# A change to a kernel

A Trainium2 kernel in raw Bass for eight cores. Each change is traced through the code before it is run; then its result is given, and at the end why.

## The inputs

From the reference program:

~~~python
kernel_name = 'mk_xattn_ffn_d1_seqx_r4_cef4a8'
~~~

The reference program's inputs, by name, type and shape, before any split over the cores:

~~~text
x: float32 [16, 256, 512]
ctx_2048: float32 [16, 256, 512]
L0_xattn_Wq: float32 [256, 256]
L0_xattn_bq: float32 [256]
L0_xattn_Wk: float32 [256, 256]
L0_xattn_bk: float32 [256]
L0_xattn_Wv: float32 [256, 256]
L0_xattn_bv: float32 [256]
L0_xattn_Wo: float32 [256, 256]
L0_xattn_bo: float32 [256]
L0_ffn_A: float32 [8, 64, 512]
L0_ffn_B: float32 [8, 512, 64]
L0_ffn_Wr: float32 [8, 512]
L0_ffn_br: float32 [8]
~~~

## The kernel

This version passes the check below. Parts that the changes do not touch are left out, as marked.

~~~python
from contextlib import ExitStack
import concourse.bass as bass
from concourse import mybir
F32 = mybir.dt.float32
F32R = mybir.dt.float32r
ALU = mybir.AluOpType
ACT = mybir.ActivationFunctionType
X_AXIS = mybir.AxisListType.X
P = 128
CORES = 8
ALL_BATCHES, C, T = 16, 256, 512
BATCHES = ALL_BATCHES // CORES
HEADS, KC = 16, 16
SCALE = float(KC) ** -0.5
E, R, D = 8, 64, 512
EPS = 1e-5
CH = C // P
DCH = D // P
QUADS = HEADS // 4
PIECES = T // P
STEPS = QUADS * PIECES
LAG = 6
UNITS = 4 * STEPS
S1_BANKS = 3
S2_BANKS = 3
TURN_EVERY = UNITS // QUADS
WARM_UPS = 3
WARM_ROWS, WARM_HIDDEN = 6, 3
PAIRS = HEADS // 2
HALF = P // 2
PARTS = 3
SPARE = 3
NORM = 14
QUAD_NORM = [0, 3, 7, 10]
ROUTE = 10
BLOCKS = T // 32
V_ROW = 3 * (KC + 1) + 32
BANK_TURNS = {
    "side": [("q1", 0), ("k1", 1), ("v0", 1), ("v1", 1), ("out0", 0), ("out1", 0), ("x_turn0", 0), ("x_turn1", 0),
             ("hidden0", 0), ("hidden_turn1", 0), ("y1", 0)],
# ... lines 41 to 47 left out
PROJECTIONS = [["k0", "q0", "k1", "q1"], ["k0", "k1", "q0", "q1"]]
STEPS_ALL = BATCHES * STEPS
PE_AT = {
# ... lines 51 to 57 left out
ACT_AT = {
    "value_first": (1, 0), "k0": (2, 2), "xn": [(1, 1), (1, 2)], "k1": (3, 2), "q0": (4, 3), "q1": (5, 2),
    "split_router": (5, 3), "value_second": [(7, 4), (14, 0)], "split_a": [(9, 0), (10, 0)],
    "split_b": [(20, 1), (21, 1)], "x_turn": [(29, 0), (30, 0)], "logits": (32, 1), "logit_exp": (32, 3),
    "hidden_turn": [(34, 0), (35, 0)],
}
DVE_AT = {
    "residual": [(25, 2), (27, 0)], "statistics2": [(25, 3), (27, 1)], "aggregate2": [(26, 1), (27, 3)],
    "x_turn": [(29, 1), (30, 1)], "route_start": (32, 1), "route_choice": (32, 2), "gate": (32, 3),
    "gate_hidden": [(33, 0), (34, 0)], "hidden_turn": [(34, 1), (35, 1)], "result0": (38, 0),
    "turn": [(4 * n + 10, 1) for n in range(BATCHES * QUADS - 1)],
    "normalise": [(11, 1), (15, 1), (19, 1), (23, 1), (27, 2), (31, 1), (35, 1)],
    "turn_back": {(16, 3): 1, (24, 1): 3, (33, 0): 5},
}
def s1_slot(unit):
    return unit + max(0, (unit - 2) // TURN_EVERY)
def turn_slot(n):
    return TURN_EVERY * (n + 1) + 2 + n
LAST_STEPS = STEPS_ALL + 1
LAST_UNITS = 4 * (LAST_STEPS - LAG)
def s2_places():
    places, free, last = [], [], {}
    for unit in range(BATCHES * UNITS):
        bank = unit % S2_BANKS if unit < LAST_UNITS else (unit - LAST_UNITS) % (S2_BANKS + 1)
        places.append(bank)
        free.append(last.get(bank))
        last[bank] = unit
    return places, free
S2_PLACE, S2_FREE = s2_places()
def stand_alone(eng, sem):
    eng.sem_inc(sem, 1)
def xattn_experts(nc, x, ctx_in, wq_t, wk_t, wv_t, wo_t, bq, bk, bv, bo, a_t, b_t, wr_t, br, out):
    with ExitStack() as stack:
        def sb(name, shape, dt=F32):
            return stack.enter_context(nc.sbuf_tensor(name, shape, dt))
        def bank(name):
            return stack.enter_context(nc.psum_tensor(name, [P, 512], F32))
        def sem(name):
            return stack.enter_context(nc.semaphore(name))
        def split(name, shape):
            return sb(f"{name}_hi", shape, F32R), sb(f"{name}_lo", shape, F32R)
# ... lines 99 to 126 left out
        max_rows = sb("max_rows", [4 * PIECES, 2, P], F32R)
        probs = sb("probs", [P, 2, 4, T])
        v_plain = sb("v_plain", [P, PIECES, C])
        v_ones = sb("v_ones", [P, QUADS, PIECES, V_ROW])
        turned = sb("turned", [P, BLOCKS, 32])
        inv_sum = sb("inv_sum", [P, BLOCKS, 1])
        normed = sb("normed", [P, BLOCKS, 32])
        heads = [sb(f"heads{c}", [P, T]) for c in range(CH)]
        x2 = [part[:, :, :].bitcast(F32) for part in (q_hi, k_hi)]
        xn2 = hidden = sb("row_tiles", [P, CH, T])
# ... lines 137 to 163 left out
        pv_bank = bank("pv_bank")
# ... lines 165 to 180 left out
        ident_set = sem("ident_set")
        passed = sem("passed")
# ... lines 183 to 195 left out
        exp_done = sem("exp_done")
        pv_done = sem("pv_done")
        norm_done = sem("norm_done")
        qk_ready = sem("qk_ready")
        qk_hi_done = sem("qk_hi_done")
        qk_raw_done = sem("qk_raw_done")
        qk_lo_done = sem("qk_lo_done")
# ... lines 203 to 208 left out
        out_ready = sem("out_ready")
# ... lines 210 to 230 left out
        xn2_done = sem("xn2_done")
        route_done = sem("route_done")
        exp_logit_done = sem("exp_logit_done")
        def quad_v(q):
            return v_ones[:, q, :, 0:4 * (KC + 1)].rearrange("p s (i k) -> p s i k", k=KC + 1)
        x_view = x.rearrange("b (c p) t -> b p c t", p=P)
        ctx_view = ctx_in.rearrange("b (c p) t -> b p c t", p=P)
        out_view = out.rearrange("b (c p) t -> b p c t", p=P)
        a_raw, b_raw = [ctx[0], xn[0]], [ctx[1], xn[1]]
        later_loads = [(wo[:, :, :], wo_t), (bo_sb[:, :], bo), (wr_raw[:, :, :], wr_t), (br_sb[:, :], br)]
        def projected(name, batch):
            return batch * 4 + PROJECTIONS[batch].index(name) + 1
        block = stack.enter_context(nc.Block())
        @block.sync
        def _(sp):
            def load_x(b):
                for c in range(CH):
                    sp.dma_start(xn[b][:, c, :], x_view[b, :, c, :]).then_inc(x_in[b][c], 16)
            def load_ctx(b):
                sp.dma_start(ctx[b][:, :, :], ctx_view[b, :, :, :]).then_inc(ctx_in_sem[b], 16)
# ... lines 251 to 265 left out
            def stack_max(n):
                b, q = n // QUADS, n % QUADS
                for m, done in enumerate((max_hi_done, max_lo_done)):
                    sp.wait_ge(done, n + 1)
                    to = q_stack[b][SPARE + 32 * m:P:HALF, 2 * q:2 * q + 2, :]
                    sp.dma_start(to.bitcast(F32), max_rows[:, m, :].bitcast(F32)).then_inc(max_rows_in[q], 16)
            def store(b, t):
                sp.wait_ge(y_done, b * 2 + (t + 1))
                stand_alone(sp, passed)
                sp.dma_start(out_view[b, :, t, :], y_out[:, t, :]).then_inc(out_stored[t], 16)
            def load_bias(to, bias, done):
                for side, half in enumerate(bias.rearrange("(m a) c -> a m c", a=2)[a] for a in range(2)):
                    sp.dma_start(to[HALF * side:HALF * side + HALF, :], half).then_inc(done, 16)
            load_x(0)
            load_ctx(0)
            sp.dma_start(wk_raw[:, :, :], wk_t).then_inc(first_weights_in[0], 16)
            sp.dma_start(wq_raw[:, :, :], wq_t).then_inc(first_weights_in[1], 16)
            load_bias(bk_sb, bk, bk_in)
            load_bias(bq_sb, bq, bq_in)
            sp.dma_start(wv[:, :, :], wv_t).then_inc(first_weights_in[2], 16)
            load_x(1)
            sp.dma_start(bv_sb[:, :], bv.partition_broadcast(P)).then_inc(bv_in, 16)
            def load_later_weights():
                for to, src in later_loads:
                    sp.dma_start(to, src).then_inc(later_weights_in, 16)
                sp.wait_ge(qk_ready, projected("q1", 0))
                sp.wait_ge(v_ready, 2)
                for half in range(2):
                    sp.dma_start(a_raw[half][:, :, :], a_t[:, 2 * half:2 * half + 2, :]).then_inc(a_in, 16)
            def load_b():
                sp.wait_ge(qk_ready, projected("q1", 1))
                sp.wait_ge(v_ready, 4)
                for half in range(2):
                    sp.dma_start(b_raw[half][:, :, :], b_t[:, 2 * half:2 * half + 2, :]).then_inc(b_in, 16)
            def load_x_again(b):
                for c in range(CH):
                    sp.wait_ge(stack_in[c], 2 * 96)
                sp.dma_start(x2[b], x_view[b, :, :, :]).then_inc(x_again_in[b], 16)
            stack_chunk(0, 0)
            load_ctx(1)
# ... lines 306 to 310 left out
            stack_max(1)
            for b in range(BATCHES):
                load_x_again(b)
            stack_max(2)
            load_b()
            for n in range(3, BATCHES * QUADS):
                stack_max(n)
            for b in range(BATCHES):
                for t in range(CH):
                    store(b, t)
            for t in range(CH):
                sp.wait_ge(out_stored[t], 16 * BATCHES)
        @block.gpsimd
        def _(pool):
            nc.gpsimd.memset(ident[:, :], 0.0).then_inc(ident_set, 1)
            nc.gpsimd.memset(v_ones[:, :, :, :], 0.0).then_inc(ident_set, 1)
            for e in range(E):
                last = nc.gpsimd.memset(rank[:, :, e:e + 1], float(E - e))
            last.then_inc(ident_set, 1)
            nc.gpsimd.memset(minus_half[:, :], -0.5).then_inc(ident_set, 1)
            pool.wait_ge(ident_set, 4)
            nc.gpsimd.affine_select(out=ident[:, :], in_=ident[:, :], compare_op=ALU.not_equal, fill=1.0, base=0,
                                    pattern=[[-1, P]], channel_multiplier=1).then_inc(ident_set, 1)
            for q in range(QUADS):
                last = nc.gpsimd.memset(quad_v(q)[:, :, :, KC:KC + 1], 1.0)
            last.then_inc(ident_set, 1)
            pool.wait_ge(ident_set, 6)
            def bias_v(b, q):
                pool.wait_ge(v_plain_done, b * 2 + 2)
                if b == 0 and q == 0:
                    pool.wait_ge(bv_in, 16)
                if b * STEPS + (4 * q + 4 - STEPS) > 0:
                    pool.wait_ge(pv_done, b * STEPS + (4 * q + 4 - STEPS))
                stand_alone(pool, passed)
                bias = bv_sb[:, 64 * q:64 * q + 64].rearrange("p (i k) -> p i k", k=KC)
                nc.gpsimd.tensor_tensor(
                    quad_v(q)[:, :, :, 0:KC], v_plain[:, :, 64 * q:64 * q + 64].rearrange("p s (i k) -> p s i k", k=KC),
                    bias.unsqueeze(1).to_broadcast([P, PIECES, 4, KC]), ALU.add).then_inc(v_ones_done, 1)
            def second_low(n):
                name = PROJECTIONS[1][n]
                hi, lo, c = *{"k": (k_hi, k_lo), "q": (q_hi, q_lo)}[name[0]], int(name[1])
                pool.wait_ge(qk_raw_done, n + 1)
                stand_alone(pool, passed)
                nc.gpsimd.tensor_tensor(lo[:, c, :], second_qk[n], hi[:, c, :], ALU.subtract).then_inc(qk_lo_done, 1)
            def normalise(batch, q):
                pool.wait_ge(norm_done, batch * NORM + (QUAD_NORM[q] + 2))
                stand_alone(pool, passed)
                half = slice(KC * (q % 2), KC * (q % 2) + KC)
                nc.gpsimd.tensor_tensor(normed[:, :, half], turned[:, :, 0:KC],
                                        inv_sum[:, :, :].to_broadcast([P, BLOCKS, KC]), ALU.mult).then_inc(norm_done, 1)
            def layernorm2(batch, c):
                pool.wait_ge(rstd2_done, batch * 2 + (c + 1))
                nc.gpsimd.tensor_scalar(xn2[:, c, :], x2[batch][:, c, :], mean_var2[:, c, 0:1], rstd2[:, c:c + 1],
                                        ALU.subtract, ALU.mult).then_inc(xn2_done, 1)
            def split_router():
                pool.wait_ge(weights_hi_done, 1)
                nc.gpsimd.tensor_tensor(wr_parts[1][:, :, :], wr_raw[:, :, :], wr_parts[0][:, :, :],
                                        ALU.subtract).then_inc(weights_lo_done, 1)
            def split_half(parts, raw, half, n):
                rows = slice(2 * half, 2 * half + 2)
                pool.wait_ge(weights_hi_done, n + 1)
                nc.gpsimd.tensor_tensor(parts[1][:, rows, :], raw[half][:, :, :], parts[0][:, rows, :],
                                        ALU.subtract).then_inc(weights_lo_done, 1)
            def root(b, stats, mean_var, var_eps, rstd, stats_sem, need, var_sem, var_count, rstd_sem):
                pool.wait_ge(stats_sem, need)
                stand_alone(pool, passed)
                nc.gpsimd.tensor_scalar(var_eps, mean_var, EPS, None, ALU.add).then_inc(var_sem, 1)
                pool.wait_ge(var_sem, var_count)
                nc.gpsimd.tensor_tensor(rstd, var_eps, minus_half[:, 0:rstd.shape[1]],
                                        ALU.pow).then_inc(rstd_sem, 1)
            def root1(batch):
                root(batch, stats1, mean_var1[:, :, 1], var_eps1[:, :], rstd1[:, :], stats1_done,
                     batch * 4 + 4, var1_done, batch + 1, rstd1_done)
            def set_shift1():
                nc.gpsimd.tensor_scalar(minus_mean1[:, :], mean_var1[:, :, 0], -1.0, None, ALU.mult).then_inc(shift1_done, 1)
                pool.wait_ge(rstd1_done, 2)
                pool.wait_ge(shift1_done, 1)
                nc.gpsimd.tensor_tensor(shift1[:, :], minus_mean1[:, :], rstd1[:, :], ALU.mult).then_inc(shift1_done, 1)
            nc.gpsimd.memset(q_stack[0][:, 4:8, :].bitcast(F32), 0.0).then_inc(q_stack_set[1], 1)
            root1(0)
            def root2(b, c):
                root(b, stats2, mean_var2[:, c:c + 1, 1], var_eps2[:, c:c + 1], rstd2[:, c:c + 1],
                     stats2_done, b * 4 + 2 * c + 2, var2_done, b * 2 + c + 1, rstd2_done)
# ... lines 394 to 400 left out
            for half in range(2):
                split_half(a_parts, a_raw, half, 1 + half)
            for q in range(2):
                normalise(0, q)
            for q in range(2):
                bias_v(1, q)
            normalise(0, 2)
            for half in range(2):
                split_half(b_parts, b_raw, half, 3 + half)
            bias_v(1, 2)
            normalise(0, 3)
            bias_v(1, 3)
            for c in range(CH):
                root2(0, c)
                layernorm2(0, c)
            normalise(1, 0)
            for c in range(CH):
                root2(1, c)
        @block.scalar
        def _(act):
            def exps(batch, step, i):
                act.wait_ge(s2_ready, batch * UNITS + (4 * step + i + 1))
                if i == 0:
                    if batch * STEPS + (step - 1) > 0:
                        act.wait_ge(pv_done, batch * STEPS + (step - 1))
                nc.scalar.activation(probs[:, step % 2, i ^ 1, :], s2_bank[S2_PLACE[batch * UNITS + 4 * step + i]][:, :], ACT.Exp,
                                     scale=SCALE).then_inc(exp_done, 1)
            def high_part(batch, name):
# ... lines 429 to 431 left out
                if batch > 0:
                    act.wait_ge(stack_in[chunk], batch * 96)
                nc.scalar.activation(hi[:, chunk, :], bank_of[name, batch][:, :], ACT.Identity,
                                     bias=bias[:, chunk:chunk + 1]).then_inc(qk_hi_done, 1)
# ... lines 436 to 438 left out
            def v_out(batch, half):
                act.wait_ge(v_ready, batch * 2 + (half + 1))
                if batch * 4 > 0:
                    act.wait_ge(v_ones_done, batch * 4)
                nc.scalar.copy(v_plain[:, 2 * half:2 * half + 2, :].rearrange("p s c -> p (s c)"),
                               bank_of[f"v{half}", batch][:, :]).then_inc(v_plain_done, 1)
            def max_high(n):
                act.wait_ge(max_turned, n + 1)
                if n:
                    act.wait_ge(max_rows_in[(n - 1) % QUADS], 32 * ((n - 1) // QUADS + 1))
                nc.scalar.copy(max_rows[:, 0, :], bank_of[f"max{n}", 0][0:4 * PIECES, 0:P]).then_inc(max_hi_done, 1)
            def x_turn(batch, t):
                act.wait_ge(x_turned, batch * 2 + (t + 1))
                if batch * 2 > 0:
                    act.wait_ge(y_ready, batch * 2)
                nc.scalar.copy(xn2_t_parts[0][:, t, :, :].rearrange("p d r -> p (d r)"),
                               bank_of[f"x_turn{t}", batch][:, :]).then_inc(xn2_t_hi_done, 1)
            def hidden_turn(batch, t):
                act.wait_ge(hidden_turned, batch * 2 + (t + 1))
                act.wait_ge(hidden_ready, batch * 2 + 2)
                nc.scalar.copy(hidden_t_parts[0][:, t, :, :].rearrange("p d r -> p (d r)"),
                               bank_of[f"hidden_turn{t}", batch][:, :]).then_inc(hidden_t_hi_done, 1)
            def layernorm1(c):
                act.wait_ge(shift1_done, 2)
                nc.scalar.activation(xn[1][:, c, :], xn[1][:, c, :], ACT.Identity, bias=shift1[:, c:c + 1],
                                     scale=rstd1[:, c:c + 1]).then_inc(xn_done, 1)
            def pair_heads(to, raw, kc):
                nc.scalar.copy(to[:, kc, :].rearrange("p (c a m) -> p c a m", c=CH, a=2),
                               raw[:, kc, :].rearrange("p (c m a) -> p c a m", c=CH, a=2)).then_inc(weights_paired, 1)
            def fill_rows(to, value, done):
                wide = to.shape[1] * T
                act.wait_ge(ident_set, 4)
                nc.scalar.activation(to.rearrange("p h t -> p (h t)"), minus_half[:, 0:1].to_broadcast([P, wide]),
                                     ACT.Copy, bias=value, scale=0.0).then_inc(done, 1)
            def split_router():
                act.wait_ge(later_weights_in, 16 * len(later_loads))
                nc.scalar.copy(wr_parts[0][:, :, :], wr_raw[:, :, :]).then_inc(weights_hi_done, 1)
            def split_half(parts, raw, half, loaded):
                act.wait_ge(loaded, 32)
                nc.scalar.copy(parts[0][:, 2 * half:2 * half + 2, :], raw[half][:, :, :]).then_inc(weights_hi_done, 1)
            def logits_out(batch):
                act.wait_ge(logits_ready, batch + 1)
                if batch > 0:
                    act.wait_ge(logit_turned, batch)
                nc.scalar.activation(logits_t[:, :], bank_of["logits", batch][0:E, 0:CH * P], ACT.Identity,
                                     bias=br_sb[:, 0:1]).then_inc(logits_t_done, 1)
            def logit_exp(batch):
                act.wait_ge(route_done, batch * ROUTE + 3)
                nc.scalar.activation(exp_logit[:, :, :], below_top[:, :, :], ACT.Exp).then_inc(exp_logit_done, 1)
            def step(g):
                for i in range(5):
# ... lines 490 to 507 left out
                        x_turn(0, ACT_AT["x_turn"].index(at))
                    if g % QUADS == 0 and 0 < g <= STEPS_ALL and i == 2:
                        max_high(g // QUADS - 1)
                    if at == ACT_AT["logits"]:
                        logits_out(0)
                    if at == ACT_AT["logit_exp"]:
                        logit_exp(0)
# ... lines 515 to 519 left out
            for n, (to, raw) in enumerate(((wk, wk_raw), (wq, wq_raw))):
                act.wait_ge(first_weights_in[n], 16)
                for kc in range(CH):
                    pair_heads(to, raw, kc)
# ... lines 524 to 541 left out
        def _(dve):
            def set_keys(c):
                nc.vector.memset(k_stack[0][:, 4 * c:4 * c + 4, :].bitcast(F32), 1.0).then_inc(k_stack_set[c], 1)
            def row_max(batch, q, piece, i):
                unit = batch * UNITS + 16 * q + 4 * piece + i
                dve.wait_ge(s1_ready, unit + 1)
                nc.vector.tensor_reduce(neg_max[:, q, i % 2, PIECES * (i // 2) + piece:PIECES * (i // 2) + piece + 1],
                                        s1_bank[s1_slot(unit) % S1_BANKS][:, :], X_AXIS, ALU.max,
                                        negate=True).then_inc(max_done, 1)
            def max_low(n):
                dve.wait_ge(max_hi_done, n + 1)
                nc.vector.tensor_tensor(max_rows[:, 1, :], bank_of[f"max{n}", 0][0:4 * PIECES, 0:P], max_rows[:, 0, :],
                                        ALU.subtract).then_inc(max_lo_done, 1)
            def low_part(name):
                chunk = int(name[1])
                hi, lo, bias = {"k": (k_hi, k_lo, bk_sb), "q": (q_hi, q_lo, bq_sb)}[name[0]]
                dve.wait_ge(qk_hi_done, projected(name, 0))
                nc.vector.scalar_tensor_tensor(
                    out=lo[:, chunk, :], in0=bank_of[name, 0][:, :], scalar=bias[:, chunk:chunk + 1],
                    in1=hi[:, chunk, :], op0=ALU.add, op1=ALU.subtract).then_inc(qk_lo_done, 1)
            def turn_quad(batch, q):
                first = batch * NORM + QUAD_NORM[q]
                if first > 0:
                    dve.wait_ge(norm_done, first)
                dve.wait_ge(pv_done, batch * STEPS + (4 * q + 4))
                nc.vector.transpose(turned[:, :, :].rearrange("p n k -> p (n k)"),
                                    pv_bank[:, :]).then_inc(norm_done, 1)
            def normalise(batch, q):
                first = batch * NORM + QUAD_NORM[q]
                dve.wait_ge(norm_done, first + 1)
                nc.vector.reciprocal(inv_sum[:, :, :], turned[:, :, KC:KC + 1]).then_inc(norm_done, 1)
                if batch == 0 or q == 0:
                    return
                dve.wait_ge(norm_done, first + 2)
                half = slice(KC * (q % 2), KC * (q % 2) + KC)
                nc.vector.tensor_tensor(normed[:, :, half], turned[:, :, 0:KC],
                                        inv_sum[:, :, :].to_broadcast([P, BLOCKS, KC]),
                                        ALU.mult).then_inc(norm_done, 1)
            def turn_back(batch, q):
                dve.wait_ge(norm_done, batch * NORM + (QUAD_NORM[q] + 3))
                if batch > 0:
                    dve.wait_ge(out_ready, batch * 2)
                nc.vector.transpose(heads[q // 2][:, :], normed[:, :, :].rearrange("p n k -> p (n k)")).then_inc(norm_done, 1)
            def turned_low(batch, parts, name, t, need_sem, need, done):
                dve.wait_ge(need_sem, need)
                hi, lo = (part[:, t, :, :].rearrange("p d r -> p (d r)") for part in parts)
                nc.vector.tensor_tensor(lo, bank_of[f"{name}{t}", batch][:, :], hi, ALU.subtract).then_inc(done, 1)
            def statistics(c, source, stats, done):
                nc.vector.bn_stats(stats[:, c, :], source[:, c, :]).then_inc(done, 1)
            def mean_variance(batch, c, stats, mean_var, done, need):
                dve.wait_ge(done, batch * 4 + need)
                stand_alone(dve, passed)
                nc.vector.bn_aggr(mean_var[:, c, :], stats[:, c, :]).then_inc(done, 1)
            def scale_rows(c, to, source, mean_var, rstd, done):
                nc.vector.tensor_scalar(to[:, c, :], source[:, c, :], mean_var[:, c, 0:1], rstd[:, c:c + 1],
                                        ALU.subtract, ALU.mult).then_inc(done, 1)
            def statistics1(batch, c):
                dve.wait_ge(x_in[batch][c], 16)
                statistics(c, xn[batch], stats1, stats1_done)
            def layernorm1(c):
                dve.wait_ge(rstd1_done, 1)
                scale_rows(c, xn[0], xn[0], mean_var1, rstd1, xn_done)
            def residual(batch, c):
                dve.wait_ge(out_ready, batch * 2 + (c + 1))
                dve.wait_ge(later_weights_in, 16 * len(later_loads))
                dve.wait_ge(x_again_in[batch], 16)
                nc.vector.scalar_tensor_tensor(
                    out=x2[batch][:, c, :], in0=bank_of[f"out{c}", batch][:, :], scalar=bo_sb[:, c:c + 1],
                    in1=x2[batch][:, c, :], op0=ALU.add, op1=ALU.add).then_inc(x2_done, 1)
            def statistics2(batch, c):
                dve.wait_ge(x2_done, batch * 2 + (c + 1))
                statistics(c, x2[batch], stats2, stats2_done)
            def layernorm2(batch, c):
                dve.wait_ge(rstd2_done, batch * 2 + (c + 1))
                scale_rows(c, xn2, x2[batch], mean_var2, rstd2, xn2_done)
# ... lines 617 to 654 left out
            def gate_hidden(batch, t):
                dve.wait_ge(route_done, batch * ROUTE + ROUTE)
                dve.wait_ge(hidden_ready, batch * 2 + (t + 1))
                nc.vector.tensor_tensor(
                    hidden[:, t, :].rearrange("p (e r) -> p e r", e=E),
                    bank_of[f"hidden{t}", batch][:, :].rearrange("p (e r) -> p e r", e=E),
                    gate[:, t, :].unsqueeze(2).to_broadcast([P, E, R]), ALU.mult).then_inc(hidden_done, 1)
            def result(batch, t):
                dve.wait_ge(y_ready, batch * 2 + (t + 1))
                if batch > 0:
                    dve.wait_ge(out_stored[t], batch * 16)
                nc.vector.tensor_tensor(y_out[:, t, :], bank_of[f"y{t}", batch][:, :], x2[batch][:, t, :],
                                        ALU.add).then_inc(y_done, 1)
            def step(g):
                for i in range(4):
                    at = (g, i)
                    if g < STEPS_ALL:
                        row_max(g // STEPS, g % STEPS // PIECES, g % PIECES, i)
                    if g % QUADS == 0 and 0 < g <= STEPS_ALL and i == 2:
                        max_low(g // QUADS - 1)
                    if at in DVE_AT["normalise"]:
                        n = DVE_AT["normalise"].index(at)
                        normalise(n // QUADS, n % QUADS)
                    if at in DVE_AT["turn_back"]:
                        n = DVE_AT["turn_back"][at]
                        turn_back(n // QUADS, n % QUADS)
                    if at in DVE_AT["residual"]:
                        residual(0, DVE_AT["residual"].index(at))
                    if at in DVE_AT["statistics2"]:
# ... lines 684 to 700 left out
                        turned_low(0, hidden_t_parts, "hidden_turn", t, hidden_t_hi_done, t + 1, hidden_t_lo_done)
                    if at == DVE_AT["result0"]:
                        result(0, 0)
                    if at in DVE_AT["turn"]:
                        n = DVE_AT["turn"].index(at)
                        turn_quad(n // QUADS, n % QUADS)
            def finish():
                turn_quad(1, 3)
                normalise(1, 3)
                turn_back(1, 3)
                for c in range(CH):
                    residual(1, c)
                    statistics2(1, c)
                    mean_variance(1, c, stats2, mean_var2, stats2_done, 2 * c + 1)
                for c in range(CH):
                    layernorm2(1, c)
                result(0, 1)
                for t in range(CH):
                    turned_low(1, xn2_t_parts, "x_turn", t, xn2_t_hi_done, t + 3, xn2_t_lo_done)
                route_start(1)
                route_choice(1)
                route_gate(1)
                for t in range(CH):
                    gate_hidden(1, t)
                for t in range(CH):
                    turned_low(1, hidden_t_parts, "hidden_turn", t, hidden_t_hi_done, t + 3, hidden_t_lo_done)
                for t in range(CH):
                    result(1, t)
# ... lines 729 to 748 left out
        def _(pe):
            def operands(batch, s, i):
                q, piece = s // PIECES, s % PIECES
                rows, pair = slice(HALF * (i % 2), HALF * (i % 2) + HALF), 2 * q + i // 2
                return q_stack[batch][rows, pair, :], k_stack[batch][rows, pair, :], slice(P * piece, P * piece + P)
            def wait_for_slot(slot):
                last = slot - S1_BANKS
                turns = max(0, (last - 1) // (TURN_EVERY + 1))
                if turns and last == turn_slot(turns - 1):
                    pe.wait_ge(max_lo_done, turns)
                elif last >= 0:
                    pe.wait_ge(max_done, last - turns + 1)
# ... lines 761 to 770 left out
            def scores_less_max(batch, s, i):
# ... lines 772 to 780 left out
                elif S2_PLACE[unit] == S2_BANKS:
                    pe.wait_ge(max_lo_done, BATCHES * QUADS)
                nc.tensor.matmul(s2_bank[S2_PLACE[unit]][:, :], keys[:, rows], queries,
                                 start=True, stop=True).then_inc(s2_ready, 1)
            def probs_times_v(batch, s):
                q, piece = s // PIECES, s % PIECES
                if piece == 0:
                    pe.wait_ge(v_ones_done, batch * 4 + (q + 1))
                    last = QUAD_NORM[q - 1] if q else QUAD_NORM[QUADS - 1] - NORM
                    if batch * NORM + (last + 1) > 0:
                        pe.wait_ge(norm_done, batch * NORM + (last + 1))
                pe.wait_ge(exp_done, batch * UNITS + (4 * s + 4))
                for i in range(4):
                    last = nc.tensor.matmul(pv_bank[32 * i:32 * i + 32, :], v_ones[:, q, piece, (KC + 1) * i:(KC + 1) * i + 32],
                                            probs[:, s % 2, i, :], start=piece == 0, stop=piece == PIECES - 1)
                last.then_inc(pv_done, 1)
            bank_free = {
                ("v0", 0): (qk_lo_done, 1), ("v1", 0): (qk_lo_done, 2), ("k0", 1): (qk_lo_done, 3),
# ... lines 799 to 813 left out
            def wait_for_bank(name, batch):
                if (name, batch) in bank_free:
                    pe.wait_ge(*bank_free[name, batch])
            def products(chunks):
                return [(part, other, chunk) for part, other in ((0, 0), (0, 1), (1, 0)) for chunk in range(chunks)]
            def project(name, batch, weights, source, c, kc):
                last = nc.tensor.matmul(bank_of[name, batch][:, :], weights[:, kc, P * c:P * c + P],
                                        source[batch][:, kc, :], start=kc == 0, stop=kc == CH - 1)
                if kc == CH - 1:
                    last.then_inc(qk_ready, 1)
            def keep_warm(n):
                for _ in range(n):
                    nc.tensor.matmul(pv_bank[:, :], b_parts[0][:, 0, 0:P], a_parts[0][:, 0, :], start=True, stop=True)
            def key(batch, c, kc):
                if kc == 0:
                    wait_for_bank(f"k{c}", batch)
                    pe.wait_ge(ctx_in_sem[batch], 16)
                if batch == 0:
                    pe.wait_ge(weights_paired, kc + 1)
                project(f"k{c}", batch, wk, ctx, c, kc)
            def query(batch, c, kc):
                if kc == 0:
                    wait_for_bank(f"q{c}", batch)
                    pe.wait_ge(xn_done, batch * 2 + 2)
                if batch == 0:
                    pe.wait_ge(weights_paired, CH + kc + 1)
                project(f"q{c}", batch, wq, xn, c, kc)
# ... lines 841 to 851 left out
            def output(batch, c, kc):
                if kc == 0:
                    wait_for_bank(f"out{c}", batch)
                    pe.wait_ge(later_weights_in, 16 * len(later_loads))
                pe.wait_ge(norm_done, batch * NORM + (QUAD_NORM[2 * kc + 1] + 4))
                last = nc.tensor.matmul(bank_of[f"out{c}", batch][:, :], wo[:, kc, P * c:P * c + P],
                                        heads[kc][:, :], start=kc == 0, stop=kc == 1)
                if kc == 1:
                    last.then_inc(out_ready, 1)
            def turn_max(n):
                if n < BATCHES * QUADS - 1:
# ... lines 863 to 869 left out
            def turn_x(batch, t):
                wait_for_bank(f"x_turn{t}", batch)
                pe.wait_ge(xn2_done, batch * 2 + (t + 1))
                for d in range(DCH):
                    last = nc.tensor.transpose(bank_of[f"x_turn{t}", batch][:, P * d:P * d + P],
                                               xn2[:, t, P * d:P * d + P], ident[:, :])
                last.then_inc(x_turned, 1)
# ... lines 877 to 882 left out
                    last = nc.tensor.matmul(bank_of["logits", batch][0:E, 0:CH * P], wr_parts[w_part][:, d, :],
                                            xn2_t_parts[part][:, :, d, :], start=n == 0, stop=n == 11)
                last.then_inc(logits_ready, 1)
            def turn_logits(batch):
                wait_for_bank("logit_turn", batch)
                pe.wait_ge(logits_t_done, batch + 1)
                stand_alone(pe, passed)
                for t in range(CH):
                    last = nc.tensor.transpose(bank_of["logit_turn", batch][:, E * t:E * t + E],
                                               logits_t[:, P * t:P * t + P], ident[0:E, 0:E])
                last.then_inc(logit_turned, 1)
# ... lines 894 to 906 left out
            def turn_hidden(batch, t):
                wait_for_bank(f"hidden_turn{t}", batch)
                pe.wait_ge(hidden_done, batch * 2 + (t + 1))
                for d in range(DCH):
                    last = nc.tensor.transpose(bank_of[f"hidden_turn{t}", batch][:, P * d:P * d + P],
                                               hidden[:, t, P * d:P * d + P], ident[:, :])
                last.then_inc(hidden_turned, 1)
            def expert_out(batch, t, unit):
                if unit == 0:
                    wait_for_bank(f"y{t}", batch)
                    pe.wait_ge(weights_lo_done, 5)
                    pe.wait_ge(hidden_t_hi_done, batch * 2 + (t + 1))
                for n in range(2 * unit, 2 * unit + 2):
                    if n == 2 * DCH:
                        pe.wait_ge(hidden_t_lo_done, batch * 2 + (t + 1))
                    part, b_part, d = products(DCH)[n]
                    last = nc.tensor.matmul(bank_of[f"y{t}", batch][:, :], hidden_t_parts[part][:, t, d, :],
                                            b_parts[b_part][:, d, :], start=n == 0, stop=n == 11)
                if unit == 5:
                    last.then_inc(y_ready, 1)
# ... lines 927 to 970 left out
            def finish():
                for c in range(CH):
                    output(1, c, 0)
                for unit in range(2):
                    expert_out(0, 1, unit)
                for c in range(CH):
                    output(1, c, 1)
                for unit in range(2, 6):
                    expert_out(0, 1, unit)
                keep_warm(WARM_ROWS)
                for t in range(CH):
                    turn_x(1, t)
                for unit in range(3):
                    expert_in(1, 0, unit)
                router(1)
                expert_in(1, 0, 3)
                turn_logits(1)
                for unit in range(4):
                    expert_in(1, 1, unit)
                keep_warm(WARM_HIDDEN)
                turn_hidden(1, 0)
                expert_out(1, 0, 0)
                turn_hidden(1, 1)
                for unit in range(1, 6):
                    expert_out(1, 0, unit)
                for unit in range(6):
                    expert_out(1, 1, unit)
            pe.wait_ge(ident_set, 6)
            for _ in range(WARM_UPS):
                nc.tensor.matmul(pv_bank[:, :], ident[:, :], v_ones[:, :, :, :].rearrange("p q s v -> p (q s v)")[:, 0:T],
                                 start=True, stop=True)
# ... lines 1002 to 1011 left out
def kernel(**inputs):
# ... lines 1013 to 1017 left out
    def columns(w):
        return w.reshape(w.shape[0], -1, P).transpose(2, 1, 0)
    def by_chunk(w):
        return w.reshape(CH, HEADS // CH, KC, -1).transpose(0, 2, 1, 3).reshape(HEADS * KC, -1)
    def chunks(v):
        return v.reshape(CH, P).transpose(1, 0)
# ... lines 1024 to 1041 left out
    args = [nc.dram_tensor(name, v.shape, mybir.dt.from_np(v.dtype), kind="ExternalInput").ap()
            for name, v in in_maps[0].items()]
    args.append(nc.dram_tensor("out_dram", (BATCHES, C, T), F32, kind="ExternalOutput").ap())
# ... lines 1045 to 1048 left out
~~~

## The check

Each version is built for the chip and then run in the instruction-level simulator with its race detector on. The run must end, and the outputs must be finite and agree with the reference within bounds. A version can fail by a data race, a semaphore race, a deadlock, NaN or inf, wrong values, a read of memory that it has not written, or a refusal by the build. The simulator fills memory that was never written with NaN and refuses most reads of bytes that still belong to an earlier tile. The race detector takes semaphore waits and drains, with what follows from them, as order. Queue order serves between TensorE's matmuls and transposes, except in the row-tile case below; on another engine it does not order a compute instruction's write after an earlier compute instruction's read, whatever the distance. It also counts as data races, when nothing orders them, two engines on one PSUM bank and 32-partition quadrant, reads included; two matmuls from different row tiles of one tiling mode into one bank and quadrant; and two Pool instructions in which different Q7 cores both read or both write the same 16 partitions, the cores being counted from each operand's start partition. A wait on an engine's compute instruction covers its earlier compute instructions. Most reads of SBUF or PSUM bytes last written under another tensor's name are refused, padding included.

## Change 1, to the kernel above

~~~diff
--- before.py
+++ after.py
@@ -30,11 +30,10 @@
 HALF = P // 2
 PARTS = 3
 SPARE = 3
-NORM = 14
-QUAD_NORM = [0, 3, 7, 10]
+PLAIN_PAIRS = 3
+LAST_TURNED = 2 * PLAIN_PAIRS
 ROUTE = 10
 BLOCKS = T // 32
-V_ROW = 3 * (KC + 1) + 32
 BANK_TURNS = {
     "side": [("q1", 0), ("k1", 1), ("v0", 1), ("v1", 1), ("out0", 0), ("out1", 0), ("x_turn0", 0), ("x_turn1", 0),
              ("hidden0", 0), ("hidden_turn1", 0), ("y1", 0)],
@@ -58,16 +57,14 @@
 ACT_AT = {
     "value_first": (1, 0), "k0": (2, 2), "xn": [(1, 1), (1, 2)], "k1": (3, 2), "q0": (4, 3), "q1": (5, 2),
     "split_router": (5, 3), "value_second": [(7, 4), (14, 0)], "split_a": [(9, 0), (10, 0)],
-    "split_b": [(20, 1), (21, 1)], "x_turn": [(29, 0), (30, 0)], "logits": (32, 1), "logit_exp": (32, 3),
+    "value_copy": [(4 * n + 10, 2) for n in range(LAST_TURNED)], "split_b": [(20, 1), (21, 1)], "x_turn": [(29, 0), (30, 0)], "logits": (32, 1), "logit_exp": (32, 3),
     "hidden_turn": [(34, 0), (35, 0)],
 }
 DVE_AT = {
     "residual": [(25, 2), (27, 0)], "statistics2": [(25, 3), (27, 1)], "aggregate2": [(26, 1), (27, 3)],
     "x_turn": [(29, 1), (30, 1)], "route_start": (32, 1), "route_choice": (32, 2), "gate": (32, 3),
     "gate_hidden": [(33, 0), (34, 0)], "hidden_turn": [(34, 1), (35, 1)], "result0": (38, 0),
-    "turn": [(4 * n + 10, 1) for n in range(BATCHES * QUADS - 1)],
-    "normalise": [(11, 1), (15, 1), (19, 1), (23, 1), (27, 2), (31, 1), (35, 1)],
-    "turn_back": {(16, 3): 1, (24, 1): 3, (33, 0): 5},
+    "turn": (4 * LAST_TURNED + 10, 1), "normalise": (4 * LAST_TURNED + 11, 1), "invert": [(16, 3), (24, 0), (32, 0)],
 }
 def s1_slot(unit):
     return unit + max(0, (unit - 2) // TURN_EVERY)
@@ -127,10 +124,12 @@
         max_rows = sb("max_rows", [4 * PIECES, 2, P], F32R)
         probs = sb("probs", [P, 2, 4, T])
         v_plain = sb("v_plain", [P, PIECES, C])
-        v_ones = sb("v_ones", [P, QUADS, PIECES, V_ROW])
-        turned = sb("turned", [P, BLOCKS, 32])
+        v_ones = sb("v_ones", [P, QUADS, PIECES, P])
+        value_sums = [sb(f"value_sums{n}", [P, T]) for n in range(2)]
+        sums = sb("sums", [P, T])
+        turned = sums[:, :].rearrange("p (n k) -> p n k", k=32)
         inv_sum = sb("inv_sum", [P, BLOCKS, 1])
-        normed = sb("normed", [P, BLOCKS, 32])
+        normed = value_sums[1][:, :].rearrange("p (n k) -> p n k", k=32)
         heads = [sb(f"heads{c}", [P, T]) for c in range(CH)]
         x2 = [part[:, :, :].bitcast(F32) for part in (q_hi, k_hi)]
         xn2 = hidden = sb("row_tiles", [P, CH, T])
@@ -196,6 +195,11 @@
         exp_done = sem("exp_done")
         pv_done = sem("pv_done")
         norm_done = sem("norm_done")
+        value_out = sem("value_out")
+        sums_in = sem("sums_in")
+        odd_in = sem("odd_in")
+        inverse_done = sem("inverse_done")
+        heads_done = sem("heads_done")
         qk_ready = sem("qk_ready")
         qk_hi_done = sem("qk_hi_done")
         qk_raw_done = sem("qk_raw_done")
@@ -231,8 +235,10 @@
         xn2_done = sem("xn2_done")
         route_done = sem("route_done")
         exp_logit_done = sem("exp_logit_done")
+        def side(q):
+            return slice(KC * (q % 2), KC * (q % 2) + KC)
         def quad_v(q):
-            return v_ones[:, q, :, 0:4 * (KC + 1)].rearrange("p s (i k) -> p s i k", k=KC + 1)
+            return v_ones[:, q, :, :].rearrange("p s (i k) -> p s i k", k=32)[:, :, :, side(q)]
         x_view = x.rearrange("b (c p) t -> b p c t", p=P)
         ctx_view = ctx_in.rearrange("b (c p) t -> b p c t", p=P)
         out_view = out.rearrange("b (c p) t -> b p c t", p=P)
@@ -285,6 +291,19 @@
             sp.dma_start(wv[:, :, :], wv_t).then_inc(first_weights_in[2], 16)
             load_x(1)
             sp.dma_start(bv_sb[:, :], bv.partition_broadcast(P)).then_inc(bv_in, 16)
+            def gather_sums(n):
+                sp.wait_ge(value_out, n + 1)
+                if n % 2 == 0 and n > 0:
+                    sp.wait_ge(heads_done, n // 2)
+                at, to = KC * ((n + 1) % 2), KC * (n % 2)
+                for i in range(4):
+                    sp.dma_start(sums[32 * i + to:32 * i + to + KC, :],
+                                 value_sums[n % 2][32 * i + at:32 * i + at + KC, :]).then_inc(sums_in, 16)
+                if n % 2:
+                    sp.wait_ge(sums_in, 64 * n)
+                    for i in range(4):
+                        rows = slice(32 * i + KC, 32 * i + 2 * KC)
+                        sp.dma_start(value_sums[0][rows, :], value_sums[1][rows, :]).then_inc(odd_in, 16)
             def load_later_weights():
                 for to, src in later_loads:
                     sp.dma_start(to, src).then_inc(later_weights_in, 16)
@@ -311,9 +330,12 @@
             stack_max(1)
             for b in range(BATCHES):
                 load_x_again(b)
+            gather_sums(0)
             stack_max(2)
             load_b()
             for n in range(3, BATCHES * QUADS):
+                if n - 2 < LAST_TURNED:
+                    gather_sums(n - 2)
                 stack_max(n)
             for b in range(BATCHES):
                 for t in range(CH):
@@ -323,7 +345,7 @@
         @block.gpsimd
         def _(pool):
             nc.gpsimd.memset(ident[:, :], 0.0).then_inc(ident_set, 1)
-            nc.gpsimd.memset(v_ones[:, :, :, :], 0.0).then_inc(ident_set, 1)
+            nc.gpsimd.memset(v_ones[:, :, :, :], 1.0).then_inc(ident_set, 1)
             for e in range(E):
                 last = nc.gpsimd.memset(rank[:, :, e:e + 1], float(E - e))
             last.then_inc(ident_set, 1)
@@ -331,10 +353,7 @@
             pool.wait_ge(ident_set, 4)
             nc.gpsimd.affine_select(out=ident[:, :], in_=ident[:, :], compare_op=ALU.not_equal, fill=1.0, base=0,
                                     pattern=[[-1, P]], channel_multiplier=1).then_inc(ident_set, 1)
-            for q in range(QUADS):
-                last = nc.gpsimd.memset(quad_v(q)[:, :, :, KC:KC + 1], 1.0)
-            last.then_inc(ident_set, 1)
-            pool.wait_ge(ident_set, 6)
+            pool.wait_ge(ident_set, 5)
             def bias_v(b, q):
                 pool.wait_ge(v_plain_done, b * 2 + 2)
                 if b == 0 and q == 0:
@@ -344,7 +363,7 @@
                 stand_alone(pool, passed)
                 bias = bv_sb[:, 64 * q:64 * q + 64].rearrange("p (i k) -> p i k", k=KC)
                 nc.gpsimd.tensor_tensor(
-                    quad_v(q)[:, :, :, 0:KC], v_plain[:, :, 64 * q:64 * q + 64].rearrange("p s (i k) -> p s i k", k=KC),
+                    quad_v(q), v_plain[:, :, 64 * q:64 * q + 64].rearrange("p s (i k) -> p s i k", k=KC),
                     bias.unsqueeze(1).to_broadcast([P, PIECES, 4, KC]), ALU.add).then_inc(v_ones_done, 1)
             def second_low(n):
                 name = PROJECTIONS[1][n]
@@ -352,12 +371,13 @@
                 pool.wait_ge(qk_raw_done, n + 1)
                 stand_alone(pool, passed)
                 nc.gpsimd.tensor_tensor(lo[:, c, :], second_qk[n], hi[:, c, :], ALU.subtract).then_inc(qk_lo_done, 1)
-            def normalise(batch, q):
-                pool.wait_ge(norm_done, batch * NORM + (QUAD_NORM[q] + 2))
-                stand_alone(pool, passed)
-                half = slice(KC * (q % 2), KC * (q % 2) + KC)
-                nc.gpsimd.tensor_tensor(normed[:, :, half], turned[:, :, 0:KC],
-                                        inv_sum[:, :, :].to_broadcast([P, BLOCKS, KC]), ALU.mult).then_inc(norm_done, 1)
+            def normalise(pair):
+                pool.wait_ge(inverse_done, pair + 1)
+                pool.wait_ge(odd_in, 64 * (pair + 1))
+                if pair == 2:
+                    pool.wait_ge(out_ready, 2)
+                nc.gpsimd.tensor_tensor(heads[pair % 2][:, :], value_sums[0][:, :], sums[:, :],
+                                        ALU.mult).then_inc(heads_done, 1)
             def layernorm2(batch, c):
                 pool.wait_ge(rstd2_done, batch * 2 + (c + 1))
                 nc.gpsimd.tensor_scalar(xn2[:, c, :], x2[batch][:, c, :], mean_var2[:, c, 0:1], rstd2[:, c:c + 1],
@@ -401,19 +421,17 @@
             for half in range(2):
                 split_half(a_parts, a_raw, half, 1 + half)
             for q in range(2):
-                normalise(0, q)
-            for q in range(2):
                 bias_v(1, q)
-            normalise(0, 2)
+            normalise(0)
+            bias_v(1, 2)
             for half in range(2):
                 split_half(b_parts, b_raw, half, 3 + half)
-            bias_v(1, 2)
-            normalise(0, 3)
             bias_v(1, 3)
+            normalise(1)
             for c in range(CH):
                 root2(0, c)
                 layernorm2(0, c)
-            normalise(1, 0)
+            normalise(2)
             for c in range(CH):
                 root2(1, c)
         @block.scalar
@@ -442,6 +460,14 @@
                     act.wait_ge(v_ones_done, batch * 4)
                 nc.scalar.copy(v_plain[:, 2 * half:2 * half + 2, :].rearrange("p s c -> p (s c)"),
                                bank_of[f"v{half}", batch][:, :]).then_inc(v_plain_done, 1)
+            def value_copy(n):
+                act.wait_ge(pv_done, PIECES * (n + 1))
+                if n % 2 == 0 and n > 0:
+                    act.wait_ge(heads_done, n // 2)
+                elif n > 1:
+                    act.wait_ge(odd_in, 64 * (n // 2))
+                    act.wait_ge(sums_in, 64 * (n - 1))
+                nc.scalar.copy(value_sums[n % 2][:, :], pv_bank[:, :]).then_inc(value_out, 1)
             def max_high(n):
                 act.wait_ge(max_turned, n + 1)
                 if n:
@@ -508,6 +534,8 @@
                         x_turn(0, ACT_AT["x_turn"].index(at))
                     if g % QUADS == 0 and 0 < g <= STEPS_ALL and i == 2:
                         max_high(g // QUADS - 1)
+                    if at in ACT_AT["value_copy"]:
+                        value_copy(ACT_AT["value_copy"].index(at))
                     if at == ACT_AT["logits"]:
                         logits_out(0)
                     if at == ACT_AT["logit_exp"]:
@@ -559,29 +587,31 @@
                 nc.vector.scalar_tensor_tensor(
                     out=lo[:, chunk, :], in0=bank_of[name, 0][:, :], scalar=bias[:, chunk:chunk + 1],
                     in1=hi[:, chunk, :], op0=ALU.add, op1=ALU.subtract).then_inc(qk_lo_done, 1)
-            def turn_quad(batch, q):
-                first = batch * NORM + QUAD_NORM[q]
+            def turn_quad(n):
+                first = 3 * (n - LAST_TURNED)
                 if first > 0:
                     dve.wait_ge(norm_done, first)
-                dve.wait_ge(pv_done, batch * STEPS + (4 * q + 4))
+                else:
+                    dve.wait_ge(heads_done, PLAIN_PAIRS)
+                dve.wait_ge(pv_done, PIECES * (n + 1))
                 nc.vector.transpose(turned[:, :, :].rearrange("p n k -> p (n k)"),
                                     pv_bank[:, :]).then_inc(norm_done, 1)
-            def normalise(batch, q):
-                first = batch * NORM + QUAD_NORM[q]
+            def normalise(n):
+                first = 3 * (n - LAST_TURNED)
+                at = KC if n % 2 == 0 else 0
                 dve.wait_ge(norm_done, first + 1)
-                nc.vector.reciprocal(inv_sum[:, :, :], turned[:, :, KC:KC + 1]).then_inc(norm_done, 1)
-                if batch == 0 or q == 0:
-                    return
+                nc.vector.reciprocal(inv_sum[:, :, :], turned[:, :, at:at + 1]).then_inc(norm_done, 1)
                 dve.wait_ge(norm_done, first + 2)
-                half = slice(KC * (q % 2), KC * (q % 2) + KC)
-                nc.vector.tensor_tensor(normed[:, :, half], turned[:, :, 0:KC],
+                nc.vector.tensor_tensor(normed[:, :, side(n)], turned[:, :, side(n)],
                                         inv_sum[:, :, :].to_broadcast([P, BLOCKS, KC]),
                                         ALU.mult).then_inc(norm_done, 1)
-            def turn_back(batch, q):
-                dve.wait_ge(norm_done, batch * NORM + (QUAD_NORM[q] + 3))
-                if batch > 0:
-                    dve.wait_ge(out_ready, batch * 2)
-                nc.vector.transpose(heads[q // 2][:, :], normed[:, :, :].rearrange("p n k -> p (n k)")).then_inc(norm_done, 1)
+            def turn_back():
+                dve.wait_ge(norm_done, 6)
+                dve.wait_ge(out_ready, 2)
+                nc.vector.transpose(heads[1][:, :], normed[:, :, :].rearrange("p n k -> p (n k)")).then_inc(heads_done, 1)
+            def invert(pair):
+                dve.wait_ge(sums_in, 128 * (pair + 1))
+                nc.vector.reciprocal(sums[:, :], sums[:, :]).then_inc(inverse_done, 1)
             def turned_low(batch, parts, name, t, need_sem, need, done):
                 dve.wait_ge(need_sem, need)
                 hi, lo = (part[:, t, :, :].rearrange("p d r -> p (d r)") for part in parts)
@@ -672,12 +702,10 @@
                         row_max(g // STEPS, g % STEPS // PIECES, g % PIECES, i)
                     if g % QUADS == 0 and 0 < g <= STEPS_ALL and i == 2:
                         max_low(g // QUADS - 1)
-                    if at in DVE_AT["normalise"]:
-                        n = DVE_AT["normalise"].index(at)
-                        normalise(n // QUADS, n % QUADS)
-                    if at in DVE_AT["turn_back"]:
-                        n = DVE_AT["turn_back"][at]
-                        turn_back(n // QUADS, n % QUADS)
+                    if at == DVE_AT["normalise"]:
+                        normalise(LAST_TURNED)
+                    if at in DVE_AT["invert"]:
+                        invert(DVE_AT["invert"].index(at))
                     if at in DVE_AT["residual"]:
                         residual(0, DVE_AT["residual"].index(at))
                     if at in DVE_AT["statistics2"]:
@@ -701,13 +729,12 @@
                         turned_low(0, hidden_t_parts, "hidden_turn", t, hidden_t_hi_done, t + 1, hidden_t_lo_done)
                     if at == DVE_AT["result0"]:
                         result(0, 0)
-                    if at in DVE_AT["turn"]:
-                        n = DVE_AT["turn"].index(at)
-                        turn_quad(n // QUADS, n % QUADS)
+                    if at == DVE_AT["turn"]:
+                        turn_quad(LAST_TURNED)
             def finish():
-                turn_quad(1, 3)
-                normalise(1, 3)
-                turn_back(1, 3)
+                turn_quad(LAST_TURNED + 1)
+                normalise(LAST_TURNED + 1)
+                turn_back()
                 for c in range(CH):
                     residual(1, c)
                     statistics2(1, c)
@@ -786,12 +813,14 @@
                 q, piece = s // PIECES, s % PIECES
                 if piece == 0:
                     pe.wait_ge(v_ones_done, batch * 4 + (q + 1))
-                    last = QUAD_NORM[q - 1] if q else QUAD_NORM[QUADS - 1] - NORM
-                    if batch * NORM + (last + 1) > 0:
-                        pe.wait_ge(norm_done, batch * NORM + (last + 1))
+                    n = batch * QUADS + q
+                    if n > LAST_TURNED:
+                        pe.wait_ge(norm_done, 1)
+                    elif n > 0:
+                        pe.wait_ge(value_out, n)
                 pe.wait_ge(exp_done, batch * UNITS + (4 * s + 4))
                 for i in range(4):
-                    last = nc.tensor.matmul(pv_bank[32 * i:32 * i + 32, :], v_ones[:, q, piece, (KC + 1) * i:(KC + 1) * i + 32],
+                    last = nc.tensor.matmul(pv_bank[32 * i:32 * i + 32, :], v_ones[:, q, piece, 32 * i:32 * i + 32],
                                             probs[:, s % 2, i, :], start=piece == 0, stop=piece == PIECES - 1)
                 last.then_inc(pv_done, 1)
             bank_free = {
@@ -853,7 +882,7 @@
                 if kc == 0:
                     wait_for_bank(f"out{c}", batch)
                     pe.wait_ge(later_weights_in, 16 * len(later_loads))
-                pe.wait_ge(norm_done, batch * NORM + (QUAD_NORM[2 * kc + 1] + 4))
+                pe.wait_ge(heads_done, batch * 2 + (kc + 1))
                 last = nc.tensor.matmul(bank_of[f"out{c}", batch][:, :], wo[:, kc, P * c:P * c + P],
                                         heads[kc][:, :], start=kc == 0, stop=kc == 1)
                 if kc == 1:
@@ -995,7 +1024,7 @@
                     expert_out(1, 0, unit)
                 for unit in range(6):
                     expert_out(1, 1, unit)
-            pe.wait_ge(ident_set, 6)
+            pe.wait_ge(ident_set, 5)
             for _ in range(WARM_UPS):
                 nc.tensor.matmul(pv_bank[:, :], ident[:, :], v_ones[:, :, :, :].rearrange("p q s v -> p (q s v)")[:, 0:T],
                                  start=True, stop=True)
~~~

### Trace

1. Hunks, in order.
- Constants: `NORM`, `QUAD_NORM` and `V_ROW` go; `PLAIN_PAIRS = 3` and `LAST_TURNED = 6` come.
- Schedules: ACT gains `value_copy` at (10,2), (14,2) … (30,2). DVE keeps one turn (34,1) and one normalise (35,1), and gains `invert` at (16,3), (24,0), (32,0).
- Buffers: `v_ones` rows become 128 wide; `value_sums[0..1]` and `sums` are new; `turned` is a view of `sums`, `normed` a view of `value_sums[1]`.
- Semaphores: `value_out`, `sums_in`, `odd_in`, `inverse_done`, `heads_done`. `quad_v` takes 16 of each head's 32 columns.
- SP: `gather_sums(0..5)`.
- Pool: memset to 1.0, `ident_set` ends at 5, `normalise(pair)`, new order.
- ACT: `value_copy`. DVE: turn, normalise and turn back for n = 6, 7; `invert`.
- PE: reuse waits for `pv_bank`, 32-column weights, `output` waits on `heads_done`, start wait 5.

2. Does the layout give the right numbers? For n=0, `side(0)` is 0:16, so PV rows 32i..32i+15 hold values and the next 16 hold the sum sixteen times. `gather_sums(0)` has `at`=16, `to`=0: the sums land opposite the even values. For n=1, `at`=0 and `to`=16, again the sums. The odd copy then moves `value_sums[1]` rows 32i+16..32i+31 into `value_sums[0]`. All 128 rows of both operands are written before the multiply. Heads rows are 32i+16(q%2)+k, as the old `half` gave. The ones half is never touched by `bias_v`, because batch 1 reuses the same `side(q)`. The values are right if the orders hold.

3. Does `ident_set` reach what is waited for? Increments: ident, v_ones, last rank, minus_half (4), affine_select (5). Both printed final waits became 5, and `fill_rows` waits for 4. The PE warm-up reads `v_ones` after its memset. This closes.

4. Is `pv_bank` reuse ordered? For n=1..6 PE waits `value_out` ≥ n, which is the ACT copy of quad n-1. For n=7 it waits `norm_done` ≥ 1, the DVE transpose of quad 6. `value_copy(n)` waits `pv_done` ≥ 4(n+1), and `turn_quad(7)` waits 32. `keep_warm` in `finish` writes the bank after `output(1,c,1)`, which needs `heads_done` 4, incremented by `turn_back` after the last transpose. No two engines meet on that bank here.

5. Are the reused SBUF buffers ordered on the ACT side? `value_copy(2)` overwrites `value_sums[0]` after `heads_done` ≥ 1, whose chain holds `inverse_done` 1 (`sums_in` 128) and `odd_in` 64. `value_copy(3)` overwrites `value_sums[1]` after `odd_in` 64 and `sums_in` 128, both readers of it. `value_copy(5)` has 128 and 256. Could gather 2 help meet that 128? It is issued only after `heads_done` 1, when 128 has already arrived in full, so no.

6. Gathers into `sums`: n=2 waits `heads_done` 1, n=4 waits 2, so Pool has finished reading `sums`. `invert(p)` waits 128(p+1): every DMA issued so far on that count. A full total is unambiguous.

7. Now the odd gathers. Trip n=0: SP waits `value_out` ≥ 1 and issues four DMAs, each 16 on `sums_in`, with no wait for them. `stack_max(2)` and `load_b` follow; their printed waits are on `max_hi_done`, `max_lo_done`, `qk_ready` and `v_ready`, none of which counts these DMAs. Trip n=1: SP waits `value_out` ≥ 2. Does that imply gather 0 landed? `value_copy(1)` has n%2 = 1 and n not above 1, so it waits only for `pv_done` ≥ 8. It does not.
SP then issues four more DMAs on `sums_in`, and only after that executes `sp.wait_ge(sums_in, 64 * n)`, 64. Eight DMAs carrying 128 may be outstanding, and any increments among them adding to 64 meet the wait.

8. Might the shared SP queue repair that? The Trainium skill's DMA page says completion is not FIFO per issuing engine, and that with two DMAs in flight on one semaphore a threshold meant for the earlier can be met by early increments of the later. It advises one semaphore per in-flight slot. So the queue gives no order between the two groups' increments on `sums_in`, and elapsed time is not order for the detector.
The wait has a purpose: the next lines write `value_sums[0]` rows 32i+16..32i+31, exactly what gather 0 reads with `at`=16. If gather 1 supplies part of the 64, that read is not covered by the wait.

9. Do the later trips repeat it? n=3: before gather 2 the count is a settled 128. Gather 2 adds 64 and gather 3 another 64, then the wait is 192. Between them `value_copy(3)` waits for `sums_in` 128 and `odd_in` 64, which do not cover gather 2. n=5 does the same with 320 over settled 256. The fault stands in all three pairs, on every schedule, since no edge orders the two groups.

10. `odd_in`: the second group (n=3) follows `value_out` 4, hence `value_copy(3)`'s `odd_in` 64. The third follows `value_copy(5)`'s 128. Each threshold is settled before the next group is issued, so this counter is sound.

11. Tail aliases. `turn_quad(6)` writes `turned` (bytes of `sums`) after `heads_done` 3, when Pool's last read is over. `normalise(6)` writes `normed` (bytes of `value_sums[1]`), whose last DMA readers are covered by `sums_in` 384 and, through `heads_done` 3, `odd_in` 192. It uses column KC for even n and 0 for odd n, the ones half. `turn_back` waits `norm_done` 6 and `out_ready` 2. All are ordered, and both views keep the name of the tensor that was written.

12. Could a cycle stop the run earlier? `invert(0)` at (16,3) needs ACT's (14,2); `invert(1)` at (24,0) needs (22,2); `value_copy(2)` at (18,2) needs Pool's `normalise(0)`, behind `bias_v(1,1)` with `pv_done` 8. No printed wait points back along these. `PE_AT`, `bank_free` and `step` are partly left out, so PE's exact slots are not settled.

13. Legality and space: Pool touches only SBUF, the ACT and DVE reads of PSUM have one PSUM input, and DMAs stay in SBUF. Growth is 2880 + 6144 − 4096 = 4928 bytes per partition; the total cannot be formed because allocations are left out.

14. Weighing: the arithmetic, PSUM hand-offs and aliases hold. The certain fault is SP's intermediate wait of 64, 192 and 320 on `sums_in`, placed after a second group of DMAs joined the same count. The overwrite of `value_sums[0]` comes after it, so the ambiguous wait is met first. The forecast is a semaphore race.

Verdict before the run: it fails with a semaphore race (chance of passing: 9 in 100).

### Result

The version failed with a semaphore race.

~~~text
SemaphoreRace: SP (I-155) waits for semaphore $144 sums_in >= 64, which can be met by SP (I-137) (incremented it to 16), SP (I-138) (incremented it to 32), SP (I-139) (incremented it to 48), SP (I-140) (incremented it to 64) and also by SP (I-150) (incremented it to 80), SP (I-151) (incremented it to 96), SP (I-152) (incremented it to 112), SP (I-153) (incremented it to 128): on hardware the wait may pass after either.
~~~

## Trying a fix

Steps 7 and 9 found it: SP (I-155) waits for `sums_in` >= 64, meant for I-137 to I-140, while I-150 to I-153 may also feed that count. A repair must take this wait before the odd gather is issued; moving it covers 64, 192 and 320 alike.

~~~diff
--- before.py
+++ after.py
@@ -296,4 +296,6 @@
                 if n % 2 == 0 and n > 0:
                     sp.wait_ge(heads_done, n // 2)
+                if n % 2:
+                    sp.wait_ge(sums_in, 64 * n)
                 at, to = KC * ((n + 1) % 2), KC * (n % 2)
                 for i in range(4):
@@ -301,5 +303,4 @@
                                  value_sums[n % 2][32 * i + at:32 * i + at + KC, :]).then_inc(sums_in, 16)
                 if n % 2:
-                    sp.wait_ge(sums_in, 64 * n)
                     for i in range(4):
                         rows = slice(32 * i + KC, 32 * i + 2 * KC)
~~~

At the moved wait exactly 64 * n has been issued on `sums_in`, so the count names every earlier gather, and the odd gather follows the wait. The odd copy still follows it too. SP now waits only for DMAs it has already issued, so no cycle is added, and no count or byte total changes. The remaining risk is a second fault hidden behind this one, above all in the left-out PE schedule; the printed hand-offs close. Chance of passing: 87 in 100.

The patched version passed the check.

The run confirms that the moved wait clears the race and that no second fault was hidden, in the simulator; the patched version was not run on a chip. It cures the fault. Given up is the overlap of an odd gather with the even one before it. "A repair must take this wait before the odd gather is issued" is too strong: separate semaphores for even and odd gathers, with every wait recounted, would also do.

## Why change 1 failed

The deciding rule is the race detector's: a wait for a count must not be satisfiable by different sets of increments that nothing orders. Before the change no DMA stood in this path: DVE transposed `pv_bank` into `turned`, and each later step of DVE or Pool waited on `norm_done`.

On a chip (not run), by the DMA page that step 8 cites, the wait can pass before gather 0 has finished, and the odd copies then write rows of `value_sums[0]` that gather 0 reads. Within one queue of one DMA engine a later packet's write comes after an earlier packet's read, so spoiled softmax sums would need the read and the overwrite of a row to run on different engines; here both DMAs move the same 16 rows of `value_sums[0]` in the same order, by that page's rule over 16 engines each, so this harm is not expected.

The trace in hindsight. The forecast was right, and by the true cause. Steps 7 and 8 decided it, and they hold. The waits for 192 and 320 in step 9 follow from the code, but the failing run stopped at the first of the three. Step 12 leaned on partly left-out schedule lines and said so; the pass of the patched version settles its deadlock doubt in the simulator, together with the space doubt of step 13, since the patch moves one wait and allocates nothing.

To carry over. When several groups of DMAs increment one semaphore, check that each wait for an intermediate total stands before the next group is issued, or that the next group is issued only after another wait has proved that the earlier group landed; issuing them from one queue does not prove it.
